# A change to a kernel

A Trainium2 kernel in raw Bass. Each change is traced through the code before it is run; then its result is given, and at the end why.

## The inputs

The reference program's inputs, by name, type and shape:

~~~text
x: float32 [16, 256, 128]
ctx_768: float32 [16, 64, 96]
mask_1x1xSxS2_bk0: bool [1, 1, 256, 64]
g_xattn: float32 [4]
g_ffn: float32 [4]
L0_xattn_Wq: float32 [128, 512]
L0_xattn_Wk: float32 [96, 512]
L0_xattn_Wv: float32 [96, 512]
L0_xattn_Wo: float32 [512, 128]
L0_xattn_bo: float32 [128]
L0_ffn_gate_w: float32 [8, 128]
L0_ffn_down_w: float32 [8, 64, 128]
L0_ffn_down_b: float32 [8, 64]
L0_ffn_up_w: float32 [8, 128, 64]
L0_ffn_up_b: float32 [8, 128]
L1_xattn_wq: float32 [128, 128]
L1_xattn_bq: float32 [128]
L1_xattn_wk: float32 [96, 128]
L1_xattn_bk: float32 [128]
L1_xattn_wv: float32 [96, 128]
L1_xattn_bv: float32 [128]
L1_xattn_wo: float32 [128, 128]
L1_xattn_bo: float32 [128]
L1_ffn_router_w: float32 [128, 8]
L1_ffn_router_b: float32 [8]
L1_ffn_we_gate: float32 [8, 128, 128]
L1_ffn_we_up: float32 [8, 128, 128]
L1_ffn_we_down: float32 [8, 128, 128]
L2_xattn_Wq: float32 [128, 1024]
L2_xattn_Wk: float32 [96, 1024]
L2_xattn_Wv: float32 [96, 1024]
L2_xattn_Wo: float32 [1024, 128]
L2_xattn_bo: float32 [128]
L2_ffn_gate_w: float32 [8, 128]
L2_ffn_gate_bias: float32 [8]
L2_ffn_w1: float32 [8, 128, 128]
L2_ffn_w3: float32 [8, 128, 128]
L2_ffn_w2: float32 [8, 128, 128]
L2_ffn_sw1: float32 [256, 128]
L2_ffn_sw3: float32 [256, 128]
L2_ffn_sw2: float32 [128, 256]
L3_xattn_ln_gamma: float32 [128]
L3_xattn_ln_beta: float32 [128]
L3_xattn_Wq: float32 [128, 1024]
L3_xattn_Wkv: float32 [96, 2048]
L3_xattn_Wo: float32 [1024, 128]
L3_xattn_bo: float32 [128]
L3_ffn_clip_x: float32 [1]
L3_ffn_clip_down: float32 [1]
L3_ffn_w_gate: float32 [352, 128]
L3_ffn_w_up: float32 [352, 128]
L3_ffn_w_down: float32 [128, 352]
~~~

## The kernel

This version passes the check below. Parts that the changes do not touch are left out, as marked.

~~~python
from collections import namedtuple
from contextlib import ExitStack
import concourse.bass as bass
from concourse import mybir
F32 = mybir.dt.float32
BF16 = mybir.dt.bfloat16
F32R = mybir.dt.float32r
U8 = mybir.dt.uint8
I32 = mybir.dt.int32
ALU = mybir.AluOpType
ACT = mybir.ActivationFunctionType
AX = mybir.AxisListType
ds = bass.ds
P = 128
BATCHES = 16
SEQ = 256
D = 128
KEYS = 64
DC = 96
TILES = BATCHES * SEQ // P
BANK = 512
# ... lines 22 to 24 left out
BN = 64
# ... lines 26 to 32 left out
        self.l, self.H, self.dh, self.K, self.scale = l, H, dh, K, dh ** -0.5
        self.C = H // 2
        self.halves = H * KEYS // BANK
        self.tile0 = TILES * l
        self.half0 = TILES * sum(b.halves for b in before)
        self.fill0 = BATCHES * sum(b.halves for b in before)
        self.small = dh < KEYS
        self.gfill0 = BATCHES * sum(b.halves for b in before if not b.small)
        self.mn0 = sum(b.H // 8 for b in before)
        self.md0 = sum(b.H // 8 for b in before if not b.small)
ATTN = []
# ... lines 44 to 53 left out
RG = 8
SLOT = 2 * P
# ... lines 56 to 62 stand in the diff
POS_OPS = 5
PICKED = {1: 8, 2: 2}
# ... lines 65 to 93 left out
class Signals:
    def __init__(self, sem):
        self.x_loaded = sem("x_loaded")
        self.small_loaded = sem("small_loaded")
# ... lines 98 to 100 left out
        self.attn_w_loaded = sem("attn_w_loaded")
# ... lines 102 to 112 left out
        self.mn_done = sem("mn_done")
# ... lines 114 to 120 stand in the diff
        self.q1_evac = sem("q1_evac")
# ... lines 122 to 125 left out
        self.add_row_made = sem("add_row_made")
# ... lines 127 to 132 left out
        self.xT_evac = sem("xT_evac")
        self.scores_done = sem("scores_done")
        self.max_done = sem("max_done")
        self.sub_done = sem("sub_done")
# ... lines 137 to 141 left out
        self.turned_evac = sem("turned_evac")
        self.out_done = sem("out_done")
        self.x_done = sem("x_done")
# ... lines 145 to 148 left out
        self.xT2_evac = sem("xT2_evac")
        self.ctx_b_done = sem("ctx_b_done")
        self.g_done = sem("g_done")
        self.g_evac = sem("g_evac")
        self.v_done = sem("v_done")
        self.v_evac = sem("v_evac")
# ... lines 155 to 170 left out
        self.router_evac = sem("router_evac")
# ... lines 172 to 175 left out
        self.rank_evac = sem("rank_evac")
# ... lines 177 to 244 left out
def is_tile(n):
    return not isinstance(n, int) or 0 <= n < TILES
def ranked(l, t):
    k, u = (t - 12) // RG, (t - 12) % RG
    return k if u == RANK_PHASE[l] and 0 <= k < 3 else None
def is_pair(n):
    return not isinstance(n, int) or 0 <= n < BATCHES // 2
def is_batch(b):
    return not isinstance(b, int) or 0 <= b < BATCHES
def done(eng, sem, n):
    if not isinstance(n, int) or n >= 0:
        eng.wait_ge(sem, n + 1)
# ... lines 257 to 262 left out
def flamingo_program(nc, io):
    with ExitStack() as ctx:
        def sb(name, shape, dt=F32):
            return ctx.enter_context(nc.sbuf_tensor(name, shape, dt))
        def ps(name, shape, dt=F32):
            return ctx.enter_context(nc.psum_tensor(name, shape, dt))
        def sem(name):
            return ctx.enter_context(nc.semaphore(name))
        S = [ps("S0", [P, 1024]), ps("S1", [P, 1024])]
        PT = ps("PT", [P, 1024])
        GV = ps("GV", [P, BANK])
        OX = ps("OX", [P, BANK])
# ... lines 275 to 281 stand in the diff
        ctxT = sb("ctxT", [P, BATCHES * KEYS])
        arena = sb("arena", [P, 12288])
        probs = arena[:, 0:4096].rearrange("p (n c) -> p n c", n=4)
        G = arena[:, 4096:8192].rearrange("p (n c) -> p n c", n=4)
        V = arena[:, 8192:10240].rearrange("p (n c) -> p n c", n=2)
# ... lines 287 to 290 left out
        wo_in = sb("wo_in", [P, 1024])
        hid3 = arena[:, :].rearrange("p (c t) -> p c t", c=3)
        M = sb("M", [P, 16, D])
        N = sb("N", [P, 16, D])
        ctx_b = sb("ctx_b", [P, 2, KEYS])
        ident = sb("ident", [P, P])
        ident_bf = sb("ident_bf", [P, P], BF16)
        ones = sb("ones", [P, P])
# ... lines 299 to 301 left out
        tg = sb("tg", [P, 8])
        bo_in = sb("bo_in", [P, 4, D])
        add_row = sb("add_row", [P, D])
        ln_g = sb("ln_g", [P, 1])
        ln_b = sb("ln_b", [P, 1])
        bq_in = sb("bq_in", [P, 1])
# ... lines 308 to 317 stand in the diff
        mask_f = sb("mask_f", [P, 2, KEYS])
# ... lines 319 to 324 left out
        xT = sb("xT", [P, 2, P])
        stats2 = sb("stats2", [P, 4, 6])
        xn2 = sb("xn2", [P, 2, D])
        nmax = sb("nmax", [P, 2, 16])
        zsum = sb("zsum", [P, 2, 16])
        zinv = sb("zinv", [P, 2, 16])
        pT = sb("pT", [P, 2, 1024])
        wd_all = sb("wd_all", [P, EXPERTS * BN])
        qT = wd_all[:, 0:2 * P].rearrange("p (a t) -> p a t", a=2)
# ... lines 334 to 431 left out
        def _(sp):
            def load(dst, src, sm):
                sp.dma_start(dst, src).then_inc(sm, 16)
# ... lines 435 to 442 stand in the diff
                    sp.dma_start(wq_in[:, 0:w], io["L1_xattn_wq"]).then_inc(s.attn_w_loaded, 16)
                    sp.dma_start(wk_in[0:DC, 0:w], io["L1_xattn_wk"]).then_inc(s.attn_w_loaded, 16)
                else:
# ... lines 446 to 456 stand in the diff
            load(gates_in[:, 4:8], io["g_ffn"].partition_broadcast(P), s.gates_loaded)
            load(clip_in[:, 0:1], io["L3_ffn_clip_x"].partition_broadcast(P), s.gates_loaded)
            load(clip_in[:, 1:2], io["L3_ffn_clip_down"].partition_broadcast(P), s.gates_loaded)
            load(bo_in[:, 0, :], io["L0_xattn_bo"].partition_broadcast(P), s.gates_loaded)
            for q in range(4):
                load(x[:, 8 * q:8 * q + 8, :], x_tok[:, 8 * q:8 * q + 8, :], s.x_loaded if q else s.x0_loaded)
            for l in range(1, 4):
                load(bo_in[:, l, :], io[f"L{l}_xattn_bo"].partition_broadcast(P), s.small_loaded)
# ... lines 465 to 471 stand in the diff
            load(mask_in[:, :, :], io["mask_1x1xSxS2_bk0"].rearrange("a b (h p) k -> p (a b h) k", p=P), s.small_loaded)
            sp.wait_ge(s.consts2, 4)
            load(wd_all[:, :], io["L0_down_T"], s.f0_loaded)
# ... lines 475 to 484 left out
            zeros = q_in[:, :, :, :].rearrange("p a c d -> p (a c d)")
# ... lines 486 to 507 left out
            def slots(l):
# ... lines 509 to 514 left out
                for j in range(SLOTS):
                    J = SLOTS * (l - 1) + j
                    sp.wait_ge(s.slot_y, J + 1)
                    sp.dma_start(sorted_rows(y_sorted, store_at, j), ys[:, J % Y_RING, :, :]).then_inc(s.y_stored[J % Y_RING], 16)
# ... lines 519 to 523 left out
            for g in range(GROUPS):
                n = 4 * group_at(3, g)
                sp.wait_ge(s.y_done, g + 1)
# ... lines 527 to 533 stand in the diff
            pool.memset(ones[:, :], 1.0).then_inc(s.consts_made, 1)
# ... lines 535 to 538 left out
            pool.memset(hmask[:, :], 1.0).then_inc(s.consts_made, 1)
# ... lines 540 to 594 left out
            def attention(a):
                def deviations(t, r):
# ... lines 597 to 608 left out
                    else:
# ... lines 610 to 613 left out
                        pool.wait_ge(s.rstd_step, NORM_STEPS * 3 + min(t + 5, TILES) + max(t, 0))
                    pool.tensor_tensor(inverse[:, r, kinds, 1], inverse[:, r, kinds, 0], neg_half[:, :].to_broadcast(wide), ALU.pow).then_inc(s.rstd_done, 1)
                def step(t, r, i, between=None):
                    T = a.tile0 + t
                    b = 2 * i + (r + 3) // 2
                    if r % 2 == 1 and is_batch(b):
# ... lines 620 to 630 stand in the diff
                            last_rows_stored(a.l - 1)
# ... lines 632 to 651 left out
                    if chunks and 0 <= t + 2 < chunks:
                        n = t + 2
                        cols = slice(256 * n, 256 * n + 256)
# ... lines 655 to 715 left out
            for b in range(0, BATCHES, 2):
                pool.load(picked, picks0[0:1, b:b + 2, :].rearrange("p b k -> p (b k)"))
                for n in range(4):
                    e = pool.snap(picked[n], min_val=0, max_val=EXPERTS - 1)
                    ins = pool.tensor_copy(wd_sel[:, b + n // 2, BN * (n % 2):BN * (n % 2) + BN], wd_all[:, ds(e * BN, BN)])
# ... lines 721 to 727 stand in the diff
            for v in range(8):
# ... lines 729 to 762 left out
        def _(act):
# ... lines 764 to 766 left out
            def gates():
                act.wait_ge(s.gates_loaded, GATES)
                act.activation(tg[:, :], gates_in[:, :], ACT.Tanh).then_inc(s.tg_made, 1)
                act.activation(sig[:, :], clip_in[:, :], ACT.Exp, scale=-1.0).then_inc(s.sig_exp, 1)
                act.wait_ge(s.tg_made, 1)
            def prep(a, between=None):
                K = a.K
                if between:
                    between()
# ... lines 776 to 782 stand in the diff
                        ins.then_inc(sm, 1)
# ... lines 784 to 797 stand in the diff
                    return
# ... lines 799 to 810 left out
            def attention(a):
                routed, rt0 = a.l in (1, 2), TILES * (a.l - 1)
                def step(t, r, i, between=None):
# ... lines 814 to 821 stand in the diff
                        pr = probs[:, (r + 1) % 4, 0:a.H * KEYS]
# ... lines 823 to 848 left out
                    def filled(k):
                        if r % 2 == 1:
# ... lines 851 to 855 left out
                            if a.l in (2, 3) and pair == 1 and kk == 0:
                                for J in range(SLOTS * (a.l - 1) - Y_RING, SLOTS * (a.l - 1)):
                                    act.wait_ge(s.y_stored[J % Y_RING], 16 * (J // Y_RING + 1))
                            dst = G[:, ds(2 * (pair % 2), 2), 256 * kk:256 * kk + 256]
                            act.activation(dst.rearrange("p b (h k) -> p h b k", h=4), GV[:, :].rearrange("p (h b k) -> p h b k", h=4, b=2),
                                           ACT.Copy).then_inc(s.g_evac, 1)
                            return
# ... lines 863 to 888 stand in the diff
            prep(ATTN[0], gates)
# ... lines 890 to 902 left out
            def gelu(b):
                done(act, s.up0_done, b)
                done(act, s.down0_done, b - 4)
                act.activation(h0[:, b % 4, :], S[b // 2 % 2][:, BANK * (b % 2):BANK * (b % 2) + SEQ], ACT.Gelu,
                               bias=w0col[:, 1, b:b + 1]).then_inc(s.act0_done, 1)
# ... lines 908 to 912 left out
                    gelu(b)
# ... lines 914 to 920 stand in the diff
                                         ACT.Copy if out is M else ACT.Identity, scale=scale)
                ins.then_inc(sm, 1)
            def moe(l, step):
                def one(d):
                    done(act, s.gu_done, d.k)
                    done(act, s.hid_done, d.k - 2)
                    act.activation(silu[:, d.k % 2, :], S[0][:, BANK * (d.k % 2):BANK * (d.k % 2) + BANK], ACT.Silu).then_inc(s.silu_done, 1)
# ... lines 928 to 969 left out
            def gate3(g):
                act.activation(xnT[:, ds(g * BANK, BANK)], xnT[:, ds(g * BANK, BANK)], ACT.Identity,
                               scale=sx[:, 1:2], bias=magic[:, :]).then_inc(s.x_scaled, 1)
            def integers_x(g):
# ... lines 974 to 977 left out
                act.activation(xq[:, ds(g, 1), :].rearrange("p a t -> p (a t)"), xnT[:, ds(g * BANK, BANK)], ACT.Identity,
                               bias=neg_magic[:, :]).then_inc(s.xq_made, 1)
# ... lines 980 to 1004 left out
            def integers_h(g):
# ... lines 1006 to 1008 left out
                act.activation(hq[:, g % 2, :, :], hid3[:, :, g * BANK:(g + 1) * BANK], ACT.Identity, bias=neg_magic[:, :]).then_inc(s.hq_made, 1)
# ... lines 1010 to 1015 left out
        @block.vector
# ... lines 1017 to 1033 stand in the diff
                routed = a.l in (1, 2)
                def normalised(n, slot):
                    return token_rows[a.l][:, n, 0:D] if routed and n < SPARSE else xn2[:, slot, :]
                def tokens(n):
                    return x[:, ds(tile(a.l, n), 1), :].rearrange("p a d -> p (a d)")
                def step(t, r, i, between=None):
                    def second_norm():
                        if is_tile(t - 2):
                            T, q = a.tile0 + t - 2, (r + 3) % 4
# ... lines 1043 to 1046 left out
                    def first_norm():
                        n = t + 4
                        if is_tile(n):
                            T = a.tile0 + n
                            dve.wait_ge(s.rstd_done, NORM_STEPS * a.l + t + 5)
# ... lines 1052 to 1061 stand in the diff
                            dve.tensor_tensor(xt, OX[:, 2 * P:3 * P], xt, ALU.add).then_inc(s.x_done, 1)
                    if is_tile(t + 4):
# ... lines 1064 to 1066 left out
                    if is_tile(t - 1):
                        dve.wait_ge(s.x_done, a.tile0 + t)
# ... lines 1069 to 1074 left out
                    if is_tile(t - 1):
                        dve.bn_stats(stats2[:, (r + 3) % 4, :], xt).then_inc(s.stats2_done, 1)
                    if is_tile(t + 4):
                        dve.wait_ge(s.stats_done, a.tile0 + t + 5)
                    if is_tile(t - 1):
                        dve.wait_ge(s.stats2_done, a.tile0 + t)
                    n = t + 2
# ... lines 1082 to 1089 stand in the diff
                        dve.bn_aggr(moments[:, r, 1, :], stats2[:, (r + 3) % 4, :]).then_inc(s.mv2_done, 1)
                    if is_tile(n):
                        dve.wait_ge(s.max_done, T + 1)
                        done(dve, s.turned, a.half0 + a.halves * (n - 4) + a.halves - 1)
                        dve.tensor_tensor(probs[:, j, 0:W].rearrange("p (h k) -> p h k", h=H), sc,
                                          nmax[:, p, 0:H].unsqueeze(2).to_broadcast([P, H, KEYS]), ALU.add).then_inc(s.sub_done, 1)
# ... lines 1096 to 1098 left out
                    if is_tile(n):
                        T, p, j = a.tile0 + n, (r + 1) % 2, (r + 1) % 4
# ... lines 1101 to 1413 left out
            def up_weights(b):
                if b % 2 == 0:
                    dve.load(picked, picks0[0:1, b:b + 2, :].rearrange("p b k -> p (b k)"))
                for k in range(2):
                    rows = slice(BN * k, BN * k + BN)
# ... lines 1419 to 1421 left out
            def add0(b):
                done(dve, s.down0_done, b)
                xb = x[:, 2 * b:2 * b + 2, :].rearrange("p t d -> p (t d)")
# ... lines 1425 to 1431 stand in the diff
                    if b + 3 < BATCHES:
# ... lines 1433 to 1677 left out
        def _(pe):
            def mm(out, lhsT, rhs, start=True, stop=True):
                return pe.matmul(out, lhsT, rhs, start=start, stop=stop)
# ... lines 1681 to 1692 left out
            def prep(a):
                K = a.K
                pe.wait_ge(s.attn_w_loaded, W_LOADS[a.l])
                if a.l == 0:
                    pe.wait_ge(s.ctxT_evac, 2)
                for q in range(a.H // 8):
                    heads = [(h, slice(P * (h // 2 % 4), P * (h // 2 % 4) + P), slice(64 * (h % 2), 64 * (h % 2) + 64))
                             for h in range(8 * q, 8 * q + 8)]
                    for h, cols, rows in heads:
                        c = h // 2
                        ins = mm(m_banks[q][h % 2][0:K, cols], wk_in[rows, c * K:c * K + K], wq_in[rows, c * P:c * P + P])
                    ins.then_inc(s.m_done, 1)
                    for h, cols, rows in heads:
                        c = h // 2
                        ins = mm(n_banks[q][h % 2][0:K, cols], wv_in[rows, c * K:c * K + K], wo_in[rows, c * P:c * P + P])
                    ins.then_inc(s.mn_done, 1)
                if a.l == 0:
                    keep_busy(WARM_MN, S[0])
                pe.wait_ge(s.m_evac, a.mn0 + a.H // 8)
                pe.wait_ge(s.n_evac, a.mn0 + a.H // 8)
            def fold(a, n):
                q, K = n // 2, a.K
# ... lines 1715 to 1722 left out
                for h in range(8 * q, 8 * q + 8):
                    c, rows = h // 2, slice(64 * (h % 2), 64 * (h % 2) + 64)
# ... lines 1725 to 1728 left out
            def rank(l, k):
# ... lines 1730 to 1737 left out
                mm(out, ones[0:1, :], base_row[:, :, :], start=False).then_inc(s.rank_done, 1)
            def keys1():
                K = DC + 1
# ... lines 1741 to 1755 stand in the diff
                def step(t, r, i, between=None):
                    n = t + 2
                    if is_tile(n):
                        T, p = a.tile0 + n, r % 2
                        gb = 2 * i + (r + 2) // 2
                        pe.wait_ge(s.xT_evac, T + 1)
                        done(pe, s.sub_done, T - 2)
# ... lines 1763 to 1768 stand in the diff
                            gs = ds(2 * (pair % 2) + ((r + 2) // 2) % 2, 1)
                        for k in range(a.halves):
                            o = S[p][:, BANK * k:BANK * k + BANK]
                            cols = slice(BANK * k, BANK * k + BANK)
                            if a.small:
                                rows = slice(64 * k, 64 * k + 64)
                                ins = mm(o, qT[rows, p, :], G[rows, ((r + 2) // 2) % 2, 0:BANK])
                            else:
                                ins = mm(o, xT[:, p, :], G[:, gs, cols].rearrange("p a c -> p (a c)"), stop=a.l != 3)
                            if a.l == 3:
# ... lines 1779 to 1785 stand in the diff
                                done(pe, s.xT_evac, a.tile0 + min(t + 2, TILES - 1))
                                done(pe, s.xT2_evac, a.tile0 + max(min(t - 4, TILES - 1), -1))
                                if routed:
                                    done(pe, s.router_evac, rt0 + max(t - 5, -1))
                                if routed and ranked(a.l, t - 1) is not None:
                                    pe.wait_ge(s.rank_evac, 3 * (a.l - 1) + ranked(a.l, t - 1) + 1)
                        else:
                            pe.wait_ge(s.x_done, a.tile0 + t)
# ... lines 1794 to 1806 left out
                    if is_tile(t + 3):
                        pe.wait_ge(s.xn_done, a.tile0 + t + 4)
                        pe.transpose(OX[:, 0:P], xn[:, (r + 3) % 2, :], ident[:, :]).then_inc(s.xT_done, 1)
                    if is_tile(t - 3):
# ... lines 1811 to 1816 stand in the diff
                            if a.small or not is_pair(pair):
                                return
                            if k == 0:
                                done(pe, s.v_evac, a.fill0 + a.halves * (2 * i + (r + 3) // 2) - 1)
                                if isinstance(t, int) and t == FIRST + 2:
                                    done(pe, s.g_evac, a.gfill0 + kk - 1)
                                if a.l == 0:
                                    pe.wait_ge(s.ctxT_evac, 2)
                            else:
                                done(pe, s.g_evac, a.gfill0 + 2 * a.halves * pair + kk - 1)
                            for h in range(4):
                                ins = mm(GV[:, P * h:P * h + P], M[0:K, 4 * kk + h, :], ctxT[0:K, ds(group_at(a.l, pair) * P, P)])
                            ins.then_inc(s.g_done, 1)
                        else:
                            b = 2 * i + (r + 2) // 2
                            if not is_batch(b):
                                return
                            par = ((r + 2) // 2) % 2
# ... lines 1835 to 1853 stand in the diff
                        done(pe, s.turned_evac, a.half0 + a.halves * (t - 1) + k)
# ... lines 1855 to 1858 left out
                    def output():
                        vb = 2 * i + r // 2
                        pe.wait_ge(s.v_evac, a.fill0 + a.halves * vb + a.halves)
                        if is_tile(t + 3):
                            pe.wait_ge(s.xT_evac, a.tile0 + t + 4)
                        if is_tile(t - 3):
                            pe.wait_ge(s.xT2_evac, a.tile0 + t - 2)
                        if routed and is_tile(t - 4):
                            pe.wait_ge(s.router_evac, rt0 + t - 3)
                        if routed and ranked(a.l, t) is not None:
                            pe.wait_ge(s.rank_evac, 3 * (a.l - 1) + ranked(a.l, t) + 1)
                        for c in range(a.C):
                            if c % 4 == 0:
                                done(pe, s.turned_evac, a.half0 + a.halves * t + c // 4)
                            ins = mm(OX[:, 2 * P:3 * P], pT[:, r % 2, P * c:P * c + P], V[:, (r // 2) % 2, P * c:P * c + P],
                                     start=(c == 0), stop=(c == a.C - 1))
                        ins.then_inc(s.out_done, 1)
                    if isinstance(t, int) and t in DRAIN:
# ... lines 1877 to 1884 stand in the diff
                        turn(0)
                    if is_tile(t) and a.halves == 2:
# ... lines 1887 to 1905 stand in the diff
            step = attention(ATTN[0])
# ... lines 1907 to 1909 left out
            pe.wait_ge(s.xT2_evac, TILES)
            pe.wait_ge(s.f0_loaded, F0)
            pe.wait_ge(s.small_loaded, SMALL)
            pe.wait_ge(s.n_evac, ATTN[2].mn0)
# ... lines 1914 to 1926 left out
            for k in range(2):
                rows = slice(BN * k, BN * k + BN)
# ... lines 1929 to 1964 left out
            def moe(l, step):
                E = ffn_tiles[l]
# ... lines 1967 to 2071 left out
                for n, d in enumerate(last):
# ... lines 2073 to 2076 left out
                        beside(step, OPENING_EXPERT[l][d.e], next_gate_up)
# ... lines 2078 to 2094 stand in the diff
            for n in range(3):
                if n == 2:
# ... lines 2097 to 2100 left out
            mm(GV[:, 0:D], ones[:, :], row_d[:, :]).then_inc(s.q3_rs, 1)
# ... lines 2102 to 2124 left out
            down3(1, 1)
            with pe.Fori(1, 4) as i:
# ... lines 2127 to 2133 stand in the diff
ROUTE = {"pooled": 1, "exp0_ready": 3, "second0_ready": 8, "picked0": 10, "gates0": 20}
Q3 = {"inverses": 6, "weights": 10, "x_scale": 3, "h_scale": 3 + GROUPS + 2}
_INS = ["x", "ctx_768", "mask_1x1xSxS2_bk0", "g_xattn", "g_ffn",
# ... lines 2137 to 2143 stand in the diff
        "L3_xattn_ln_gamma", "L3_xattn_ln_beta", "L3_xattn_Wo", "L3_xattn_bo",
        "L3_ffn_clip_x", "L3_ffn_clip_down", "L3_ffn_w_gate", "L3_ffn_w_up", "L3_ffn_w_down"]
def kernel(**inputs):
# ... lines 2147 to 2149 left out
    nc = bacc.Bacc("TRN2", target_bir_lowering=False, num_devices=1)
# ... lines 2151 to 2162 stand in the diff
        wq = np.asarray(inputs[f"L{l}_xattn_Wq"])
        if l == 3:
            wk, wv = np.split(np.asarray(inputs["L3_xattn_Wkv"]), 2, axis=1)
# ... lines 2166 to 2173 left out
        laid_out[name] = inputs[name]
    for name in laid_out:
        a = np.ascontiguousarray(laid_out[name])
        arrays[f"in_{name}"] = a
        io[name] = nc.dram_tensor(f"in_{name}", a.shape, mybir.dt.from_np(a.dtype), kind="ExternalInput").ap()
    io["out"] = nc.dram_tensor("out", (BATCHES, SEQ, D), F32, kind="ExternalOutput").ap()
# ... lines 2180 to 2182 left out
~~~

## The check

Each version is built for the chip and then run in the instruction-level simulator with its race detector on. The run must end, and the outputs must be finite and agree with the reference within bounds. A version can fail by a data race, a semaphore race, a deadlock, NaN or inf, wrong values, a read of memory that it has not written, or a refusal by the build. The simulator fills memory that was never written with NaN and refuses most reads of bytes that still belong to an earlier tile. The race detector takes semaphore waits and drains, with what follows from them, as order. Queue order serves between TensorE's matmuls and transposes, except in the row-tile case below; on another engine it does not order a compute instruction's write after an earlier compute instruction's read, whatever the distance. It also counts as data races, when nothing orders them, two engines on one PSUM bank and 32-partition quadrant, reads included; two matmuls from different row tiles of one tiling mode into one bank and quadrant; and two Pool instructions in which different Q7 cores both read or both write the same 16 partitions, the cores being counted from each operand's start partition. A wait on an engine's compute instruction covers its earlier compute instructions. Most reads of SBUF or PSUM bytes last written under another tensor's name are refused, padding included.

## Change 1, to the kernel above

~~~diff
--- before.py
+++ after.py
@@ -56,7 +56,7 @@
 CAP = SPARSE * P + SLOT
 SLOTS = 2 * SPARSE * P // SLOT + EXPERTS - 1
 ROW = D + 1
-X_RING, Y_RING = 6, 4
+X_RING, Y_RING = 10, 4
 SCATTER_FROM = {1: 20, 2: 21}
 PICK_OPS, PICK0 = {1: 19, 2: 26}, {1: 20, 2: 96}
 LAST_PICK0 = {1: PICK0[1] + 3 * 19, 2: PICK0[2] + 3 * 26}
@@ -114,7 +114,8 @@
         self.m_done = sem("m_done")
         self.m_evac = sem("m_evac")
         self.n_evac = sem("n_evac")
-        self.kvm_made = sem("kvm_made")
+        self.attn_done = sem("attn_done")
+        self.attn_evac = sem("attn_evac")
         self.kT_done = sem("kT_done")
         self.wq1_copied = sem("wq1_copied")
         self.q1_done = sem("q1_done")
@@ -275,7 +276,6 @@
         halves = lambda t: (t[:, 0:BANK], t[:, BANK:2 * BANK])
         m_banks = [halves(PT), halves(S[0])]
         n_banks = [(GV[:, :], OX[:, :]), halves(S[1])]
-        n1_banks = [halves(S[1]), (GV[:, :], S[0][:, 0:BANK])]
         x = sb("x", [P, TILES, D])
         xnT_wide = sb("xnT", [P, SPARSE + TILES * P])
         xnT = xnT_wide[:, SPARSE:]
@@ -308,10 +308,11 @@
         hmask = sb("hmask", [P, 16])
         half_heads = sb("half_heads", [P, 8])
         bq_scaled = sb("bq_scaled", [P, 1])
-        wvT1 = sb("wvT1", [P, DC + 1])
         table = sb("table", [P, 1])
-        kvm_a = arena[:, 10368:10368 + 8 * (DC + 1)].rearrange("p (h k) -> p h k", h=8)
-        kvm_b = arena[:, 11392:11392 + 8 * (DC + 1)].rearrange("p (h k) -> p h k", h=8)
+        v_blocks_in = arena[0:DC + 1, 10368:10880]
+        v_blocks = N[0:DC + 1, 0:4, :].rearrange("p h d -> p (h d)").rearrange("p (e c) -> p e c", e=2)
+        wo1 = N[:, 4, :]
+        attnT = N[:, 5:7, :]
         kT = M[:, 0:8, :].rearrange("p h d -> p (h d)")
         wq1 = M[:, 8, :]
         mask_in = sb("mask_in", [P, 2, KEYS], U8)
@@ -435,8 +436,10 @@
             def attention_weights(a):
                 l = a.l
                 if l:
-                    sp.wait_ge(s.mn_done, a.mn0)
+                    sp.wait_ge(s.mn_done, a.md0)
                 if l == 2:
+                    sp.wait_ge(s.kT_done, 2)
+                    sp.wait_ge(s.n_evac, a.mn0)
                     sp.wait_ge(s.wq1_copied, 1)
                 w = a.H * a.dh
                 if l == 1:
@@ -446,11 +449,12 @@
                     sp.dma_start(wq_in[:, 0:w], io[f"L{l}_q_T"]).then_inc(s.attn_w_loaded, 16)
                     sp.dma_start(wk_in[:, 0:w * DC // P], io[f"L{l}_k_T"]).then_inc(s.attn_w_loaded, 16)
                     sp.dma_start(wv_in[:, 0:w * DC // P], io[f"L{l}_v_T"]).then_inc(s.attn_w_loaded, 16)
-                wo = io[f"L{l}_xattn_Wo"] if l != 1 else io["L1_xattn_wo"]
+                wo = io[f"L{l}_xattn_Wo"] if l != 1 else io["L1_o_rows"]
                 sp.dma_start(wo_in[:, 0:w].rearrange("p (c n) -> p c n", n=D),
                              wo.rearrange("(c p) n -> p c n", p=P)).then_inc(s.attn_w_loaded, 16)
                 if l == 1:
                     sp.dma_start(wk_in[DC:DC + 1, 0:P], io["L1_xattn_bk"].rearrange("(a n) -> a n", a=1)).then_inc(s.attn_w_loaded, 16)
+                    sp.dma_start(v_blocks_in, io["L1_v_blocks"]).then_inc(s.attn_w_loaded, 16)
             sp.dma_start(ctx_in[:, :, :], io["ctx_768"].rearrange("b k d -> (b k) d").rearrange("(n p) d -> p n d", p=P)).then_inc(s.ctx_loaded, 16)
             attention_weights(ATTN[0])
             load(gates_in[:, 0:4], io["g_xattn"].partition_broadcast(P), s.gates_loaded)
@@ -465,7 +469,6 @@
             load(ln_g[:, :], io["L3_xattn_ln_gamma"].rearrange("(p a) -> p a", a=1), s.small_loaded)
             load(ln_b[:, :], io["L3_xattn_ln_beta"].rearrange("(p a) -> p a", a=1), s.small_loaded)
             load(bq_in[:, :], io["L1_xattn_bq"].rearrange("(p a) -> p a", a=1), s.small_loaded)
-            load(wvT1[:, :], io["L1_v_T"], s.small_loaded)
             load(router_b[:, :], io["L1_ffn_router_b"].partition_broadcast(P), s.small_loaded)
             load(gbias[:, :], io["L2_ffn_gate_bias"].partition_broadcast(P), s.small_loaded)
             load(gwT[:, :, :].rearrange("p a e -> p (a e)"), io["gates_T"], s.small_loaded)
@@ -527,7 +530,7 @@
                 sp.dma_start(out_tok[:, n:n + 4, :], x[:, n:n + 4, :]).then_inc(stored[g % 2], 16)
             for n in range(2):
                 sp.wait_ge(stored[n], 16 * (GROUPS // 2))
-        W_LOADS = [64, 128, 192, 256]
+        W_LOADS = [64, 144, 208, 272]
         @block.gpsimd
         def _(pool):
             pool.memset(ident[:, :], 0.0).then_inc(s.consts_made, 1)
@@ -620,11 +623,6 @@
                         par = ((r + 3) // 2) % 2
                         done(pool, s.v_done, a.fill0 + a.halves * (b - 2) + a.halves - 1)
                         pool.tensor_copy(ctx_b[0:DC + 1, par, :], ctxT[0:DC + 1, ds(batch_at(a.l, b) * KEYS, KEYS)]).then_inc(s.ctx_b_done, 1)
-                    if a.l == 0 and isinstance(t, int) and t in (25, 27):
-                        pool.wait_ge(s.small_loaded, SMALL)
-                        half, heads = (kvm_a, slice(0, 8)) if t == 25 else (kvm_b, slice(8, 16))
-                        pool.tensor_tensor(half[:, :, :], wvT1[:, :].unsqueeze(1).to_broadcast([P, 8, DC + 1]),
-                                           hmask[:, heads].unsqueeze(2).to_broadcast([P, 8, DC + 1]), ALU.mult).then_inc(s.kvm_made, 1)
                     deviations(t, r)
                     if a.l in (2, 3):
                         if t == -2:
@@ -721,7 +719,6 @@
                     if n % 2:
                         ins.then_inc(s.wd_made, 1)
             pool.wait_ge(s.m_evac, ATTN[2].mn0)
-            pool.wait_ge(s.mn_done, ATTN[2].mn0)
             step = attention(ATTN[1])
             opening(step)
             straight(step)
@@ -776,7 +773,7 @@
                 for q in range(a.H // 8):
                     for out, banks, sm, func, scale in ((M, m_banks[q], s.m_evac, ACT.Copy, a.scale),
                                                         (N, n_banks[q], s.n_evac, ACT.Identity, tg[0:K, a.l:a.l + 1])):
-                        act.wait_ge(s.m_done if out is M else s.mn_done, (a.md0 if out is M else a.mn0) + q + 1)
+                        act.wait_ge(s.m_done if out is M else s.mn_done, a.md0 + q + 1)
                         by_parity = out[0:K, 8 * q:8 * q + 8, :].rearrange("p (c e) d -> p e c d", e=2)
                         for e in range(2):
                             ins = act.activation(by_parity[:, e, :, :], banks[e][0:K, :].rearrange("p (c d) -> p c d", d=D), func, scale=scale)
@@ -784,14 +781,11 @@
             def keys1(q):
                 act.wait_ge(s.kT_done, q + 1)
                 act.activation(kT[:, BANK * q:BANK * q + BANK], S[0][:, BANK * q:BANK * q + BANK], ACT.Copy).then_inc(s.m_evac, 1)
-            def values1(q):
-                a1 = ATTN[1]
-                act.wait_ge(s.mn_done, a1.mn0 + q + 1)
-                by_parity = N[0:a1.K, 8 * q:8 * q + 8, :].rearrange("p (c e) d -> p e c d", e=2)
-                for e in range(2):
-                    ins = act.activation(by_parity[:, e, :, :], n1_banks[q][e][0:a1.K, :].rearrange("p (c d) -> p c d", d=D),
-                                         ACT.Identity, scale=tg[0:a1.K, 1:2])
-                ins.then_inc(s.n_evac, 1)
+            def values1():
+                act.wait_ge(s.attn_w_loaded, W_LOADS[1])
+                act.activation(N[0:DC + 1, 0:4, :].rearrange("p h d -> p (h d)"), v_blocks_in, ACT.Copy).then_inc(s.n_evac, 1)
+            def output1():
+                act.activation(wo1, wo_in[:, 0:D], ACT.Copy).then_inc(s.n_evac, 1)
             def route_exponential(l, t):
                 k, u = (t - 12) // 8, (t - 12) % 8
                 if t < 12 or k > 2:
@@ -814,8 +808,10 @@
                     if a.l == 0 and isinstance(t, int):
                         if t in (32, 33):
                             keys1(t - 32)
-                        if t in (34, 35):
-                            values1(t - 34)
+                        if t == 34:
+                            values1()
+                        if t == 35:
+                            output1()
                     n = t + 1
                     if is_tile(n):
                         done(act, s.sub_done, a.tile0 + n)
@@ -863,26 +859,34 @@
                         b = 2 * i + (r + 2) // 2
                         if not is_batch(b):
                             return
-                        done(act, s.v_done, a.fill0 + a.halves * b + k)
+                        done(act, s.v_done, a.fill0 + a.halves * b + (1 if a.small else k))
+                        if a.small:
+                            act.activation(V[:, ((r + 2) // 2) % 2, 0:2 * P], S[(r + 1) % 2][:, BANK:BANK + 2 * P], ACT.Copy).then_inc(s.v_evac, 2)
+                            return
                         if k == 0:
                             done(act, s.out_done, a.tile0 + 2 * b - 3)
                         act.activation(V[:, ((r + 2) // 2) % 2, BANK * k:BANK * k + BANK], GV[:, :], ACT.Copy).then_inc(s.v_evac, 1)
-                    if a.halves == 2:
+                    if a.halves == 2 and not a.small:
                         filled(0)
                     n = t
                     if is_tile(n):
                         for k in range(a.halves):
                             done(act, s.turned, a.half0 + a.halves * n + k)
-                            done(act, s.out_done, a.tile0 + n - 2)
+                            if not a.small:
+                                done(act, s.out_done, a.tile0 + n - 2)
                             act.activation(pT[:, r % 2, BANK * k:BANK * k + BANK], PT[:, BANK * k:BANK * k + BANK],
                                            ACT.Copy).then_inc(s.turned_evac, 1)
                     if a.small and is_tile(t + 3):
                         done(act, s.q1_done, t + 3)
                         done(act, s.scores_done, a.tile0 + t + 1)
-                        act.activation(qT[:, (r + 3) % 2, :], GV[:, 0:P], ACT.Identity, scale=a.scale, bias=bq_scaled[:, :]).then_inc(s.q1_evac, 1)
+                        act.activation(qT[:, (r + 3) % 2, :], (GV if t < 0 else S[(r + 1) % 2])[:, 0:P], ACT.Identity, scale=a.scale, bias=bq_scaled[:, :]).then_inc(s.q1_evac, 1)
                     if between:
                         between()
                     filled(a.halves - 1)
+                    if a.small and is_tile(t):
+                        done(act, s.attn_done, t)
+                        done(act, s.out_done, a.tile0 + t - 2)
+                        act.activation(attnT[:, r % 2, :], GV[:, 0:P], ACT.Copy).then_inc(s.attn_evac, 1)
                     if routed:
                         route_exponential(a.l, t)
                 return step
@@ -914,7 +918,7 @@
             def fold_evac(a, n):
                 out, sm, made, scale = ((M, s.m_evac, s.m_done, a.scale), (N, s.n_evac, s.mn_done, tg[0:DC, a.l:a.l + 1]))[n % 2]
                 q = n // 2
-                act.wait_ge(made, (a.md0 if out is M else a.mn0) + q + 1)
+                act.wait_ge(made, a.md0 + q + 1)
                 by_parity = out[0:DC, 8 * q:8 * q + 8, :].rearrange("p (c e) d -> p e c d", e=2)
                 for e in range(2):
                     ins = act.activation(by_parity[:, e, :, :], (GV, OX)[e][0:DC, :].rearrange("p (c d) -> p c d", d=D),
@@ -1017,17 +1021,14 @@
         def _(dve):
             dve.memset(ctxT[DC:P, :], 1.0).then_inc(s.ctx_ones, 1)
             def prep(a):
-                if a.l:
-                    dve.wait_ge(s.add_row_made, 2 * a.l)
-                dve.tensor_scalar(add_row[:, :], bo_in[:, a.l, :], tg[:, a.l:a.l + 1], 1.0 if a.small else 1.0 / a.H, ALU.mult, ALU.mult).then_inc(s.add_row_made, 1)
-                dve.wait_ge(s.add_row_made, 2 * a.l + 1)
+                n = 2 * max(a.l - 1, 0)
+                if n:
+                    dve.wait_ge(s.add_row_made, n)
+                dve.tensor_scalar(add_row[:, :], bo_in[:, a.l, :], tg[:, a.l:a.l + 1], 1.0 / a.H, ALU.mult, ALU.mult).then_inc(s.add_row_made, 1)
+                dve.wait_ge(s.add_row_made, n + 1)
                 row = N[DC:DC + 1, 0:a.H, :]
                 bias = add_row[DC:DC + 1, :].unsqueeze(1).to_broadcast([1, a.H, D])
-                if a.small:
-                    dve.wait_ge(s.n_evac, a.mn0 + a.H // 8)
-                    dve.tensor_tensor(row[:, 0, :], row[:, 0, :], add_row[DC:DC + 1, :], ALU.add).then_inc(s.add_row_made, 1)
-                else:
-                    dve.tensor_copy(row, bias).then_inc(s.add_row_made, 1)
+                dve.tensor_copy(row, bias).then_inc(s.add_row_made, 1)
             def attention(a):
                 H = a.H
                 W = H * KEYS
@@ -1052,10 +1053,22 @@
                             done(dve, s.xT_done, T - 2)
                             dve.tensor_scalar(xn[:, r % 2, :], tokens(n), moments[:, r, 0, 0:1],
                                               inverse[:, r, 0, 1:2], ALU.subtract, ALU.mult).then_inc(s.xn_done, 1)
+                    def score_max():
+                        n = t + 2
+                        if is_tile(n):
+                            p = r % 2
+                            dve.wait_ge(s.scores_done, a.tile0 + n + 1)
+                            dve.tensor_reduce(nmax[:, p, 0:H], S[p][:, 0:W].rearrange("p (h k) -> p h k", h=H), AX.X, ALU.max,
+                                              negate=True).then_inc(s.max_done, 1)
+                    if a.small:
+                        score_max()
                     if is_tile(t - 1):
                         T, xt = a.tile0 + t - 1, tokens(t - 1)
                         dve.wait_ge(s.out_done, T + 1)
-                        if a.l == 3:
+                        if a.small:
+                            dve.scalar_tensor_tensor(out=xt, in0=GV[:, 0:P], scalar=tg[:, 1:2], in1=xt,
+                                                     op0=ALU.mult, op1=ALU.add).then_inc(s.x_done, 1)
+                        elif a.l == 3:
                             dve.scalar_tensor_tensor(out=xt, in0=OX[:, 2 * P:3 * P], scalar=mask_row[:, (r + 1) % 2:(r + 1) % 2 + 1], in1=xt,
                                                      op0=ALU.add, op1=ALU.add).then_inc(s.x_done, 1)
                         else:
@@ -1082,8 +1095,8 @@
                     if is_tile(n):
                         T, p, j = a.tile0 + n, r % 2, (r + 2) % 4
                         sc = S[p][:, 0:W].rearrange("p (h k) -> p h k", h=H)
-                        dve.wait_ge(s.scores_done, T + 1)
-                        dve.tensor_reduce(nmax[:, p, 0:H], sc, AX.X, ALU.max, negate=True).then_inc(s.max_done, 1)
+                        if not a.small:
+                            score_max()
                     if is_tile(t + 4):
                         dve.bn_aggr(moments[:, r, 0, :], stats[:, r, :]).then_inc(s.mv_done, 1)
                     if is_tile(t - 1):
@@ -1425,7 +1438,6 @@
                 dve.tensor_tensor(xb, PT[:, BANK * (b % 2):BANK * (b % 2) + SEQ], xb, ALU.add).then_inc(s.x0_done, 1)
             for b in range(3):
                 up_weights(b)
-            prep(ATTN[1])
             step1 = attention(ATTN[1])
             for b in range(BATCHES):
                 def batch():
@@ -1741,15 +1753,6 @@
                 pe.wait_ge(s.attn_w_loaded, W_LOADS[1])
                 for q in range(2):
                     mm(S[0][:, BANK * q:BANK * q + BANK], wk_in[0:K, 0:P], ctxT[0:K, BANK * q:BANK * q + BANK]).then_inc(s.kT_done, 1)
-            def values1(q):
-                K = DC + 1
-                pe.wait_ge(s.kvm_made, q + 1)
-                if q == 1:
-                    pe.wait_ge(s.m_evac, ATTN[1].mn0 + 1)
-                for h in range(8):
-                    cols = slice(P * (h // 2), P * (h // 2) + P)
-                    ins = mm(n1_banks[q][h % 2][0:K, cols], (kvm_a, kvm_b)[q][:, h, :], wo_in[:, 0:P])
-                ins.then_inc(s.mn_done, 1)
             def attention(a):
                 H, K = a.H, a.K
                 routed, rt0 = a.l in (1, 2), TILES * (a.l - 1)
@@ -1763,6 +1766,7 @@
                         if a.small:
                             pe.wait_ge(s.q1_evac, n + 1)
                             pe.wait_ge(s.kbd_made, gb + 1)
+                            done(pe, s.v_evac, a.fill0 + 2 * min((t + 1) // 2, BATCHES - 1) + 1)
                         else:
                             pair = i + (r + 2) // 4
                             pe.wait_ge(s.g_evac, a.gfill0 + 2 * a.halves * pair + 2 * a.halves)
@@ -1779,7 +1783,13 @@
                                 ins = mm(o.rearrange("p (h k) -> p h k", h=8), ident_bf[:, :],
                                          mask_add[:, p, :].unsqueeze(1).to_broadcast([P, 8, KEYS]), start=False)
                         ins.then_inc(s.scores_done, 1)
-                    if is_tile(t + 3) or is_tile(t - 3) or (routed and is_tile(t - 4)):
+                    if a.small:
+                        done(pe, s.xT_evac, a.tile0 + min(t + 2, TILES - 1))
+                        done(pe, s.xT2_evac, a.tile0 + max(min(t - 4, TILES - 1), -1))
+                        done(pe, s.router_evac, max(t - 5, -1))
+                        if ranked(a.l, t - 1) is not None:
+                            pe.wait_ge(s.rank_evac, ranked(a.l, t - 1) + 1)
+                    elif is_tile(t + 3) or is_tile(t - 3) or (routed and is_tile(t - 4)):
                         if isinstance(t, int):
                             done(pe, s.x_done, a.tile0 + min(t - 1, TILES - 1))
                             if not is_tile(t - 1):
@@ -1811,6 +1821,30 @@
                         pe.wait_ge(s.xn2_done, a.tile0 + t - 2)
                         src = token_rows[a.l][:, t - 3, 0:D] if routed and t - 3 < SPARSE else xn2[:, (r + 1) % 2, :]
                         pe.transpose(OX[:, P:2 * P], src, ident[:, :]).then_inc(s.xT2_done, 1)
+                    def output1():
+                        out = GV[:, 0:P]
+                        pe.wait_ge(s.attn_evac, t)
+                        mm(out, ones[0:1, :], bo_in[0:1, 1, :], stop=False)
+                        mm(out, attnT[:, (r + 1) % 2, :], wo1, start=False).then_inc(s.out_done, 1)
+                    def values1():
+                        b = 2 * i + (r + 2) // 2
+                        if r % 2 == 1 or not is_batch(b):
+                            return
+                        pe.wait_ge(s.ctx_b_done, BATCHES + b + 1)
+                        done(pe, s.v_evac, a.fill0 + 2 * b - 1)
+                        for e in range(2):
+                            ins = mm(S[(r + 1) % 2][64 * e:64 * e + 64, BANK:BANK + 2 * P], ctx_b[0:DC + 1, ((r + 2) // 2) % 2, :], v_blocks[:, e, :])
+                        ins.then_inc(s.v_done, 2)
+                    def heads1():
+                        pe.wait_ge(s.v_evac, a.fill0 + 2 * (2 * i + r // 2) + 2)
+                        done(pe, s.x_done, a.tile0 + t - 1)
+                        for c in range(8):
+                            if c % 4 == 0:
+                                done(pe, s.turned_evac, a.half0 + 2 * t + c // 4)
+                            rows = slice(32 * (c % 4), 32 * (c % 4) + 32)
+                            ins = mm(GV[rows, 0:P], V[:, (r // 2) % 2, 32 * c:32 * c + 32], pT[:, r % 2, P * c:P * c + P],
+                                     start=c < 4, stop=c >= 4)
+                        ins.then_inc(s.attn_done, 1)
                     def fill(k):
                         if r % 2 == 1:
                             pair, kk = i + (r + 5) // 4, k + (a.halves if r == 1 else 0)
@@ -1835,19 +1869,16 @@
                             if k == 0:
                                 pe.wait_ge(s.ctx_b_done, BATCHES * a.l + b + 1)
                                 m = b + 1 if not isinstance(b, int) else min(b + 1, BATCHES - 1)
-                                if a.small:
-                                    pe.wait_ge(s.q1_evac, t + 3)
-                                else:
-                                    done(pe, s.g_evac, a.gfill0 + a.halves * m + a.halves - 1)
+                                done(pe, s.g_evac, a.gfill0 + a.halves * m + a.halves - 1)
                             else:
                                 done(pe, s.v_evac, a.fill0 + a.halves * b + k - 1)
-                                if a.small:
-                                    pe.wait_ge(s.q1_evac, t + 4)
                             rhs = N[0:DC + 1, 8 * k:8 * k + 8, :].rearrange("p (c e) d -> p e c d", e=2)
                             for e in range(2):
                                 ins = mm(GV[64 * e:64 * e + 64, :].rearrange("p (c d) -> p c d", d=D), ctx_b[0:DC + 1, par, :], rhs[:, e, :, :])
                             ins.then_inc(s.v_done, 1)
-                    if a.halves == 2:
+                    if a.small and is_tile(t - 1):
+                        output1()
+                    if a.halves == 2 and not a.small:
                         fill(0)
                     def turn(k):
                         pe.wait_ge(s.probs_done, a.tile0 + t + 1)
@@ -1877,8 +1908,6 @@
                         pe.wait_ge(s.sub_done, a.tile0 + TILES - 1)
                         if a.l == 0 and t == 31:
                             keys1()
-                        elif a.l == 0 and t in (33, 34):
-                            values1(t - 33)
                         else:
                             keep_busy(WARM_DRAIN, S[0][:, 0:P] if a.l else S[1][:, 0:P])
                     if is_tile(t):
@@ -1887,19 +1916,22 @@
                         turn(1)
                     if a.small and is_tile(t + 3):
                         pe.wait_ge(s.xT_evac, a.tile0 + t + 4)
-                        if r % 2 == 0:
-                            done(pe, s.v_evac, a.fill0 + a.halves * (2 * i + (r + 2) // 2))
+                        q1 = GV if t < 0 else S[(r + 1) % 2]
+                        if t < 0:
+                            done(pe, s.q1_evac, t + 2)
                         else:
-                            done(pe, s.v_evac, a.fill0 + a.halves * (2 * i + (r + 1) // 2) + a.halves - 1)
-                        mm(GV[:, 0:P], wq1, xT[:, (r + 3) % 2, :]).then_inc(s.q1_done, 1)
+                            done(pe, s.sub_done, a.tile0 + t + 1)
+                        mm(q1[:, 0:P], wq1, xT[:, (r + 3) % 2, :]).then_inc(s.q1_done, 1)
                     if between:
                         between()
-                    if not a.small:
+                    if a.small:
+                        values1()
+                        if is_tile(t):
+                            heads1()
+                    else:
                         fill(a.halves - 1)
-                    if is_tile(t):
-                        output()
-                    if a.small:
-                        fill(1)
+                        if is_tile(t):
+                            output()
                 return step
             prep(ATTN[0])
             pe.wait_ge(s.add_row_made, 2)
@@ -2078,17 +2110,16 @@
                     else:
                         next_gate_up()
                     down(d)
-            pe.wait_ge(s.add_row_made, 4)
             straight(step1)
             step2 = attention(ATTN[2])
             moe(1, step2)
             pe.wait_ge(s.hid_done, k0[2])
-            pe.wait_ge(s.add_row_made, 6)
+            pe.wait_ge(s.add_row_made, 4)
             straight(step2)
             step3 = attention(ATTN[3])
             moe(2, step3)
             pe.wait_ge(s.hid_done, k_end)
-            pe.wait_ge(s.add_row_made, 8)
+            pe.wait_ge(s.add_row_made, 6)
             straight(step3)
             pe.wait_ge(s.q_step, Q3["weights"])
             pe.wait_ge(s.q_round, 27)
@@ -2127,7 +2158,7 @@
                 for r in range(2):
                     down3(2 * i + r, r)
 GATES = 5 * 16
-SMALL = 11 * 16
+SMALL = 10 * 16
 F0 = 5 * 16
 WARM_UP, WARM_WEIGHTS, WARM_MN, WARM_DRAIN = 8, 2, 6, 2
 WARM_POOLED, WARM_PICKS, WARM_COLUMNS = 4, 14, 6
@@ -2137,7 +2168,7 @@
         "L0_xattn_Wo", "L0_xattn_bo",
         "L0_ffn_down_b", "L0_ffn_up_b",
         "L1_xattn_wq", "L1_xattn_bq", "L1_xattn_wk", "L1_xattn_bk",
-        "L1_xattn_wo", "L1_xattn_bo",
+        "L1_xattn_bo",
         "L1_ffn_router_w", "L1_ffn_router_b", "L1_ffn_we_gate", "L1_ffn_we_up", "L1_ffn_we_down",
         "L2_xattn_Wo", "L2_xattn_bo",
         "L2_ffn_gate_bias",
@@ -2151,12 +2182,19 @@
     arrays, io = {}, {}
     laid_out = {
         "gates_T": np.concatenate([np.asarray(inputs["L0_ffn_gate_w"]).T, np.asarray(inputs["L2_ffn_gate_w"]).T], axis=1),
-        "L1_v_T": np.concatenate([np.asarray(inputs["L1_xattn_wv"]), np.asarray(inputs["L1_xattn_bv"])[None, :]], axis=0).T,
+        "L1_o_rows": np.asarray(inputs["L1_xattn_wo"]).reshape(2, 4, 16, D).transpose(1, 0, 2, 3).reshape(P, D),
+        "L1_v_blocks": np.zeros((DC + 1, 2, 8, 32), np.float32),
         "L0_down_T": np.asarray(inputs["L0_ffn_down_w"]).transpose(2, 0, 1).reshape(D, EXPERTS * BN),
         "L0_up_T": np.asarray(inputs["L0_ffn_up_w"]).transpose(2, 0, 1).reshape(BN, EXPERTS * D),
     }
     def by_head_pair(w):
         return w.T.reshape(-1, P, w.shape[0]).transpose(1, 0, 2).reshape(P, -1)
+    wv1 = np.concatenate([np.asarray(inputs["L1_xattn_wv"]), np.asarray(inputs["L1_xattn_bv"])[None, :]], axis=0).reshape(DC + 1, 8, 2, 8)
+    for e in range(2):
+        for c in range(8):
+            at = 16 * (c // 4) + 8 * e
+            laid_out["L1_v_blocks"][:, e, c, at:at + 8] = wv1[:, c, e, :]
+    laid_out["L1_v_blocks"] = laid_out["L1_v_blocks"].reshape(DC + 1, 512)
     def by_expert(w, shared):
         return np.concatenate([w.transpose(2, 0, 1), shared.reshape(2, P, D).transpose(2, 0, 1)], axis=1).reshape(D, -1)
     for l in (0, 2, 3):
~~~

### Trace

1. Hunks in order.
- `X_RING` goes from 6 to 10.
- Semaphores: `kvm_made` goes; `attn_done` and `attn_evac` come.
- `n1_banks`, `wvT1`, `kvm_a` and `kvm_b` go. Views of `arena` (`v_blocks_in`) and of `N` (`v_blocks`, `wo1`, `attnT`) come.
- SP: the layer 2 weight load gets new waits; layer 1 loads `L1_o_rows` and `L1_v_blocks`; `W_LOADS` and `SMALL` change.
- Pool: the mask products and one `mn_done` wait go.
- ACT: `values1`/`output1` copies, V evacuation from S, q1 evacuation from GV or S, and attnT evacuation.
- DVE: `prep(ATTN[1])` goes, `score_max` moves earlier in layer 1, and the residual reads GV.
- PE: `output1`, `values1`, `heads1`, new OX waits, and q1 in S for t>=0.
- Host: two rearranged weights.

2. Load counts. Layer 0 has 4 loads, 64. Layer 1 has wq, wk, wo, bk and v_blocks, 80 more: 144. Layers 2 and 3 add 64 each: 208, 272. One small load is removed: 11 to 10. All match.

3. Counts with layer 1 gone from `mn_done`. Layer 0 makes 2, layer 2 reaches 4, and the waits now use `md0` (2, then 4). `n_evac` gets 2 from layer 0, then one each from `values1` and `output1`: 4 = `ATTN[2].mn0`. `add_row_made` is 2, 4, 6 for layers 0, 2, 3; DVE waits n = 0, 2, 4, and PE waits 2, 4, 6. These agree.

4. Weight math. `v_blocks[:, e, :]` has column 32c + 16(c//4) + 8e + d, holding head 2c+e. `values1` puts keys on partitions 64e..64e+63, as in the pT blocks. `heads1` adds block c into partitions 32(c%4).., so an attnT row is 32(c%4)+16(c//4)+8e+d. `reshape(2,4,16,D).transpose(1,0,2,3)` gives wo exactly that row order. The value bias comes through ctx_b row 96 of ones. The output bias is `ones[0:1]` times `bo_in[0:1,1]`, all scaled by `tg[:,1:2]` on DVE. The sum is right.

5. Accumulation bits in `heads1`: c=0..3 start in four different quadrants of GV, c=4..7 add in the same four. The Trainium skill's PSUM page says first_mm clears bank × quadrants written, so no start clears another group. M=32 at partitions 0/32/64/96 is legal, and K=128 throughout leaves one row tile.

6. Do the N writes at layer 0's t=34 and 35 hit N still being read? The last layer 0 value fill is b=15 at t=28, and ACT waited for its `v_done`. DVE's row 96 write came before that fill through `add_row_made`. Closed. `wo1` is full 128 rows, written before PE's `pe.wait_ge(s.n_evac, ATTN[2].mn0)`; `attnT` is written by ACT before `attn_evac`. The staged arena columns 10368:10880 and `wo_in` are overwritten only after SP's `n_evac` >= 4.

7. pT lost its `out_done` wait. Tile t reuses the slot that `heads1(t-2)` read; ACT waited `attn_done` >= t-1 at the end of step t-2. For t=0, `turned` comes from PE after layer 0's outputs. The V slot for b at t=2b-2 was last read by tile 2b-3 = t-1, covered by `attn_done` >= t in ACT step t-1. Both hold.

8. attnT: ACT writes slot t%2 after `done(act, s.out_done, a.tile0 + t - 2)`, which is the reader of that slot. PE `output1` at step t waits `attn_evac` >= t, tile t-1, slot (t-1)%2. Correct at t=1 and at t=32 (value 32).

9. GV. In step t, `output1(t-1)` comes after `attn_evac`. DVE reads it after `out_done`; `heads1(t)` waits `x_done` >= tile0+t. ACT reads after `attn_done`, and the next write waits for that evacuation. q1 for tiles 0, 1, 2 sits in GV at t=-3..-1; `heads1(0)` follows the scores wait `q1_evac` >= 3. After tile 31, PE's step 34 waits `xn2_done` of tile 31, which follows the DVE read of GV.

10. S banks for t>=0. q1(t+3) goes to S[(t+1)%2] bank 0 after `sub_done` of tile t+1. At even t, `values1` takes S[1] bank 1, after that same wait; its last trip is t=28, where q1(31) still waits. The scores of step t+1 wait `q1_evac` >= t+4, and `v_evac` through b=(t'+1)//2. At t'=1 that is b=1, value fill0+4, matching two increments of 2. At t'=29 it is b=15, fill0+32. No engine pair overlaps.

11. Is t=-2 safe? `values1` for b=0 writes S[1] bank 1, where `gelu(15)` reads in the layer 0 feed-forward. Scores of tile 0 already take S[0] in that step; where batch 15 stands against t=-2 is in left-out lines. On the printed lines, ACT's q1 evacuation of tile 0 precedes PE's t=-2 scores, but the order of the last `gelu` to it is not shown. This stays open.

12. OX. Layer 1 no longer writes columns 2P:3P. The new waits at step t name tile t+2 of xT, t-4 of xT2, t-5 of the router and `ranked(t-1)`: exactly what step t-1 put there, and what the old `output()` waited for. At t=0 they are tile0+2, tile0-1, none, none. The negatives are safe.

13. Cycle check, middle step t. PE scores need ACT's step t-1. `output1` needs ACT's end of step t-1, which needs `heads1(t-1)`. q1 needs DVE's `sub(t+1)` of step t-1, which sits behind `out_done(t-2)`, issued in PE step t-1. `heads1(t)` needs `x_done(t-1)`, DVE step t, after `score_max(t+2)` whose scores PE issued first. No cycle.

14. Removed waits. Pool keeps `m_evac` >= 4, which follows `kT_done` at t=31, after layer 0's last read of G. DVE's dropped `n_evac` wait guarded only the removed N row. PE's new keep_busy at t=33, 34 writes S[1] columns 0:P, with no reader. S[0] stays for `keys1`.

15. `score_max` early: T, p, j are still set before the subtraction, and `max_done` is waited for there. The new DVE instruction has one PSUM tensor input. DVE prep of layer 2 and the layer 2 fold write N, and `wo1`/`attnT` now live longer; their place is left out. A fold behind PE's last `output1`, with DVE past `out_done`, would order both.

16. `X_RING` 10: the ring's allocation and waits are left out, so the space total cannot be formed.

17. Weighing. No printed line yields a fault. The riskiest new access is the S[1] bank 1 sharing between values and scores, closed by `done(pe, s.v_evac, a.fill0 + 2 * min((t + 1) // 2, BATCHES - 1) + 1)`. What remains is a possible race at t=-2 and the larger ring. The forecast is a pass.

Verdict before the run: it passes the check (chance of passing: 77 in 100).

### Result

The version passed the check. It also gave the right result on a Trainium2 chip.

## Why change 1 passed

A near version failed with a data race:

~~~text
PsumBankConflict: PSUM bank conflict (core 0): Activation READ(GV) and the earlier PE WRITE(GV) both use PSUM bank 6, partitions 0-31, and nothing orders them: the earlier instruction is PE instruction #603 and engine Activation is only synchronized with PE instructions through #602.
Prior Instruction I-13288 :  PE Matmult wait:S[v_evac]>=16 out=[dt.float32@GV_set+256:[[512, 64], [1, 256]]] in=[dt.float32@N_set:[[2048, 97], [1, 256]], dt.float32@ctx_b_set:[[128, 97], [1, 64]]] start_tensor_calc=True stop_tensor_calc=True tile_size=(128, 64) tile_position=(0, 0) 
[cut]
~~~

From that version to this one (the hunks that bear on the fault; 4 others are left out):

~~~diff
--- before.py
+++ after.py
@@ -862,5 +862,5 @@
                         done(act, s.v_done, a.fill0 + a.halves * b + (1 if a.small else k))
                         if a.small:
-                            act.activation(V[:, ((r + 2) // 2) % 2, 0:2 * P], GV[:, 2 * P:4 * P], ACT.Copy).then_inc(s.v_evac, 2)
+                            act.activation(V[:, ((r + 2) // 2) % 2, 0:2 * P], S[(r + 1) % 2][:, BANK:BANK + 2 * P], ACT.Copy).then_inc(s.v_evac, 2)
                             return
                         if k == 0:
@@ -880,5 +880,5 @@
                         done(act, s.q1_done, t + 3)
                         done(act, s.scores_done, a.tile0 + t + 1)
-                        act.activation(qT[:, (r + 3) % 2, :], GV[:, 0:P], ACT.Identity, scale=a.scale, bias=bq_scaled[:, :]).then_inc(s.q1_evac, 1)
+                        act.activation(qT[:, (r + 3) % 2, :], (GV if t < 0 else S[(r + 1) % 2])[:, 0:P], ACT.Identity, scale=a.scale, bias=bq_scaled[:, :]).then_inc(s.q1_evac, 1)
                     if between:
                         between()
@@ -1767,4 +1767,5 @@
                             pe.wait_ge(s.q1_evac, n + 1)
                             pe.wait_ge(s.kbd_made, gb + 1)
+                            done(pe, s.v_evac, a.fill0 + 2 * min((t + 1) // 2, BATCHES - 1) + 1)
                         else:
                             pair = i + (r + 2) // 4
@@ -1834,13 +1834,14 @@
                         done(pe, s.v_evac, a.fill0 + 2 * b - 1)
                         for e in range(2):
-                            ins = mm(GV[64 * e:64 * e + 64, 2 * P:4 * P], ctx_b[0:DC + 1, ((r + 2) // 2) % 2, :], v_blocks[:, e, :])
+                            ins = mm(S[(r + 1) % 2][64 * e:64 * e + 64, BANK:BANK + 2 * P], ctx_b[0:DC + 1, ((r + 2) // 2) % 2, :], v_blocks[:, e, :])
                         ins.then_inc(s.v_done, 2)
                     def heads1():
                         pe.wait_ge(s.v_evac, a.fill0 + 2 * (2 * i + r // 2) + 2)
+                        done(pe, s.x_done, a.tile0 + t - 1)
                         for c in range(8):
                             if c % 4 == 0:
                                 done(pe, s.turned_evac, a.half0 + 2 * t + c // 4)
                             rows = slice(32 * (c % 4), 32 * (c % 4) + 32)
-                            ins = mm(GV[rows, P:2 * P], V[:, (r // 2) % 2, 32 * c:32 * c + 32], pT[:, r % 2, P * c:P * c + P],
+                            ins = mm(GV[rows, 0:P], V[:, (r // 2) % 2, 32 * c:32 * c + 32], pT[:, r % 2, P * c:P * c + P],
                                      start=c < 4, stop=c >= 4)
                         ins.then_inc(s.attn_done, 1)
@@ -1916,6 +1917,10 @@
                     if a.small and is_tile(t + 3):
                         pe.wait_ge(s.xT_evac, a.tile0 + t + 4)
-                        done(pe, s.q1_evac, t + 2)
-                        mm(GV[:, 0:P], wq1, xT[:, (r + 3) % 2, :]).then_inc(s.q1_done, 1)
+                        q1 = GV if t < 0 else S[(r + 1) % 2]
+                        if t < 0:
+                            done(pe, s.q1_evac, t + 2)
+                        else:
+                            done(pe, s.sub_done, a.tile0 + t + 1)
+                        mm(q1[:, 0:P], wq1, xT[:, (r + 3) % 2, :]).then_inc(s.q1_done, 1)
                     if between:
                         between()
~~~

The fragile place is layer 1, where ACT evacuates `q1` while PE is already in `values1`. PE issues the q1 matmul, then `values1()` with no wait on that evacuation.

In the near version both used bank GV: `mm(GV[:, 0:P], wq1, ...)`, then `mm(GV[64 * e:64 * e + 64, 2 * P:4 * P], ...)`. The message's write is at offset 256, has 97 rows from `ctx_b_set` and waits `v_evac>=16`. That is `done(pe, s.v_evac, a.fill0 + 2 * b - 1)` with b=0 and `fill0` 16, so t=-2. The ACT read is likely the q1 evacuation of tile 1: `q1_done` orders it only through #602, and #603 is the e=0 value matmul. Disjoint columns do not help.

Here values go to `S[(r + 1) % 2][..., BANK:BANK + 2 * P]`, S[1] bank 1 at even t. q1 stays in GV for t<0 and uses bank 0 of `S[(r + 1) % 2]` for t>=0 (S[1] at even t, S[0] at odd t), after `sub_done`. The next scores in S[1] wait for `v_evac` through batch `(t + 1) // 2`.

The deciding rule, in the message and on the skill's PSUM page, is that two engines on one bank and quadrant must be ordered, whichever columns they touch.

The trace in hindsight. The forecast was right. Steps 9 and 10 decided it, by following the users of GV and of the two S[1] banks.

Step 3 is false in "Layer 0 makes 2", "layer 2 reaches 4" (it starts from 1, and layer 2's 16 heads make two groups of 8, so 3), "(2, then 4)", "`n_evac` gets 2 from layer 0" and "4 = `ATTN[2].mn0`". The message's `v_evac>=16` at b=0 makes `fill0` 16, so layer 0 has one half and 8 heads. It makes 1, `md0` for layer 2 is 1, and `ATTN[2].mn0` is 1+2=3, met by 1+1+1 `n_evac` increments. Step 6's "`n_evac` >= 4" and step 14's "`m_evac` >= 4" are likewise 3. The conclusions survive.

Step 11 rested on left-out lines; the pass settles its doubt about `gelu` for the checker. Step 16's space doubt is settled by the build, and step 15 also leaned on unseen places.

To carry over. When results share a PSUM bank in different columns, check each PE write against the other engine's evacuation of the previous result there, starting at the first warm-up trip. Either an order from waits or drains, or a separate bank or quadrant, must close it.
